# A change to a kernel

A Trainium2 kernel in Tile. Each change is traced through the code before it is run; then its result is given, and at the end why.

## The inputs

From the reference program:

~~~python
kernel_name = 'mk_prb_d2_jaxref_r4_730af6'
~~~

The reference program's inputs, by name, type and shape:

~~~text
L0_attn_x: float32 [1, 4096, 256]
L0_attn_W_q: float32 [256, 256]
L0_attn_W_k: float32 [256, 256]
L0_attn_W_v: float32 [256, 256]
L0_attn_W_g: float32 [256, 256]
L0_attn_W_o: float32 [256, 256]
L0_attn_log_decay: float32 [256]
L0_ffn_expert_sel: float32 [16, 256]
L0_ffn_keys: float32 [16, 256, 128]
L0_ffn_values: float32 [16, 128, 256]
L1_attn_Wg: float32 [4, 256, 256]
L1_attn_bg: float32 [4, 256]
L1_attn_Wv: float32 [4, 256, 256]
L1_attn_bv: float32 [4, 256]
L1_attn_Wd: float32 [4, 256, 256]
L1_attn_bd: float32 [4, 256]
L1_attn_gate_W: float32 [256, 4]
L1_ffn_gate_w: float32 [8, 256]
L1_ffn_gate_b: float32 [8]
L1_ffn_expert_bias: float32 [8]
L1_ffn_w1: float32 [8, 256, 1024]
L1_ffn_b1: float32 [8, 1024]
L1_ffn_w2: float32 [8, 1024, 256]
L1_ffn_b2: float32 [8, 256]
~~~

## The kernel

This version passes the check below.

~~~python
from contextlib import ExitStack
import numpy as np
import concourse.bass as bass
import concourse.tile as tile
from concourse import mybir
from concourse._compat import with_exitstack
from concourse.masks import make_identity, make_upper_triangular
F32 = mybir.dt.float32
I32 = mybir.dt.int32
AF = mybir.ActivationFunctionType
ALU = mybir.AluOpType
AX = mybir.AxisListType
P = 128
T, D = 4096, 256
DC = D // P
CHUNK = 32
TB = 512
NB = T // TB
NT = TB // P
NTT = T // P
E0, H0 = 16, 128
EG = 4
SG = 2
M = 4
E1, FF = 8, 1024
FC = FF // P
SL = 256
SN = SL // P
NS = (T + E1 * (SL - 1)) // SL
NG = M + E1
EPS = 1e-5
RG = T + SL
PADS = E1 * RG
PE = mybir.EngineType.PE
@with_exitstack
def tile_two_layers(
    ctx: ExitStack,
    tc: tile.TileContext,
    x: bass.AP,
    w_qkgvo: bass.AP,
    log_decay: bass.AP,
    e_sel: bass.AP,
    e_keys: bass.AP,
    e_vals: bass.AP,
    w_scan: bass.AP,
    b_scan: bass.AP,
    w_gate: bass.AP,
    gate_b: bass.AP,
    expert_bias: bass.AP,
    w1: bass.AP,
    b1: bass.AP,
    w2: bass.AP,
    b2: bass.AP,
    out: bass.AP,
):
    nc = tc.nc
    const = ctx.enter_context(tc.tile_pool(name="const", bufs=1))
    dram = ctx.enter_context(tc.tile_pool(name="dram", bufs=1, space=bass.MemoryType.DRAM))
    res = ctx.enter_context(tc.tile_pool(name="res", bufs=1))
    small = ctx.enter_context(tc.tile_pool(name="small", bufs=3))
    ident = const.tile([P, P], F32, name="ident")
    make_identity(nc, ident)
    before = const.tile([P, P], F32, name="before")
    make_upper_triangular(nc, before, val=1.0, diag=False)
    ones = const.tile([P, P], F32, name="ones")
    nc.gpsimd.memset(ones, 1.0)
    eps = const.tile([P, 1], F32, name="eps")
    nc.gpsimd.memset(eps, EPS)
    xs = {}
    def load_x(b):
        xs[b] = res.tile([P, NT, D], F32, name=f"x_{b}", tag="x", bufs=5)
        nc.sync.dma_start(out=xs[b], in_=x[b * TB : (b + 1) * TB, :].rearrange("(n p) d -> p n d", p=P))
    load_x(0)
    dec = const.tile([P, 1], F32, name="dec")
    nc.sync.dma_start(out=dec, in_=log_decay[0:1, 0:1].broadcast_to([P, 1]))
    nc.scalar.activation(dec, dec, AF.Sigmoid)
    step = const.tile([P, P], F32, name="step")
    nc.vector.tensor_scalar(step, ones, dec, None, ALU.mult)
    nc.vector.memset(step.rearrange("p (g c) -> p g c", c=CHUNK)[:, :, 0:1], 0.0)
    mask = const.tile([P, P], F32, name="mask")
    nc.vector.tensor_tensor_scan(mask, step, ident, 0.0, ALU.mult, ALU.add)
    last = res.tile([P, M, DC], F32, name="last")
    iota = const.tile([P, NS], I32, name="iota")
    nc.gpsimd.iota(iota, pattern=[[1, NS]], base=0, channel_multiplier=0)
    count = const.tile([P, NS], F32, name="count")
    nc.vector.tensor_copy(count, iota)
    rank = const.tile([P, E1], F32, name="rank")
    nc.vector.tensor_scalar(rank, count[:, :E1], -1.0, float(E1), ALU.mult, ALU.add)
    ids = const.tile([P, NTT], I32, name="ids")
    nc.gpsimd.iota(ids, pattern=[[P, NTT]], base=0, channel_multiplier=1)
    region = const.tile([P, E1], F32, name="region")
    nc.vector.tensor_scalar(region, count[:, :E1], float(RG), None, ALU.mult)
    run = const.tile([P, E1], F32, name="run")
    nc.vector.tensor_copy(run, region)
    keep = const.tile([P, E1, NT], F32, name="keep")
    nc.vector.memset(keep, 1.0)
    nc.vector.memset(keep[:, :, 0:1], 0.0)
    pad = const.tile([P, D + 1], F32, name="pad")
    nc.gpsimd.memset(pad, 0.0)
    nc.gpsimd.memset(pad[:, D : D + 1].bitcast(I32), T)
    sel_d = [dram.tile([E0, TB], F32, name=f"sel_d_{b}") for b in range(NB)]
    comb_d = [dram.tile([M, TB], F32, name=f"comb_d_{b}") for b in range(NB)]
    xs_d = dram.tile([PADS + SL, D + 1], F32, name="xs_d")
    base_d = dram.tile([T + 1, D], F32, name="base_d")
    def layernorm(xt, xn, mv, rstd):
        st = small.tile([P, NT, nc.vector.BN_STATS_DIM], F32, name="st")
        for n in range(NT):
            nc.vector.bn_stats(st[:, n, :], xt[:, n, :])
            nc.vector.bn_aggr(mv[:, n, :], st[:, n, :])
        sd = small.tile([P, NT], F32, name="sd")
        nc.scalar.activation(sd, mv[:, :, 1], AF.Sqrt, bias=eps)
        nc.vector.reciprocal(rstd, sd)
        for n in range(NT):
            nc.vector.tensor_scalar(
                xn[:, n, :D], xt[:, n, :], mv[:, n, 0:1], rstd[:, n : n + 1], ALU.subtract, ALU.mult
            )
    def transposed(ps, dst, src):
        for c in range(DC):
            pt = ps.tile([P, TB], F32, name="pt", tag="ps")
            for n in range(NT):
                nc.tensor.transpose(pt[:, n * P : (n + 1) * P], src[:, n, c * P : (c + 1) * P], ident)
            nc.scalar.copy(dst[:, c, :], pt)
            yield
    def first_max(wk, lg, nt, k, name):
        top = wk.tile([P, nt], F32, name=f"top_{name}")
        nc.vector.tensor_reduce(top, lg, AX.X, ALU.max)
        oh = wk.tile([P, nt, k], F32, name=f"oh_{name}")
        nc.vector.tensor_tensor(oh, lg, top.unsqueeze(2).broadcast_to([P, nt, k]), ALU.is_equal)
        nc.vector.tensor_tensor(oh, oh, rank[:, E1 - k :].unsqueeze(1).broadcast_to([P, nt, k]), ALU.mult)
        lead = wk.tile([P, nt], F32, name=f"lead_{name}")
        nc.vector.tensor_reduce(lead, oh, AX.X, ALU.max)
        nc.vector.tensor_tensor(oh, oh, lead.unsqueeze(2).broadcast_to([P, nt, k]), ALU.is_equal)
        return top, oh
    w_scan_sb = const.tile([P, 3, M, DC, D], F32, name="w_scan_sb")
    bs = const.tile([P, 3, M, DC], F32, name="bs")
    sk = ctx.enter_context(tc.tile_pool(name="scan", bufs=1))
    psc1 = ctx.enter_context(tc.tile_pool(name="ps_scan", bufs=3, space=bass.MemoryType.PSUM))
    xn1T = {}
    def scans(b):
        acc = sk.tile([P, DC, TB], F32, name=f"acc1_{b}", tag="acc1", bufs=2)
        sums[b] = acc
        for m in range(M):
            cb = sk.tile([P, TB], F32, name=f"cb_{b}_{m}", tag="cb", bufs=3)
            nc.sync.dma_start(out=cb, in_=comb_d[b][m : m + 1, :].broadcast_to([P, TB]))
            for ec in range(DC):
                pp = []
                for i in range(3):
                    p = psc1.tile([P, TB], F32, name=f"p{i}_{b}_{m}_{ec}", tag="sc")
                    for c in range(DC):
                        nc.tensor.matmul(
                            p, w_scan_sb[:, i, m, c, ec * P : (ec + 1) * P], xn1T[b][:, c, :],
                            start=(c == 0), stop=(c == DC - 1),
                        )
                    pp.append(p)
                acts = []
                for i, f in enumerate((AF.Sigmoid, AF.Tanh, AF.Sigmoid)):
                    t = sk.tile([P, TB], F32, name=f"act{i}_{b}_{m}_{ec}", tag=f"act{i}", bufs=2)
                    nc.scalar.activation(t, pp[i], f, bias=bs[:, i, m, ec : ec + 1])
                    acts.append(t)
                g, v, a = acts
                nc.vector.tensor_mul(v, g, v)
                nc.vector.tensor_scalar(a, a, 0.998, 0.001, ALU.mult, ALU.add)
                h = sk.tile([P, TB], F32, name=f"h_{b}_{m}_{ec}", tag="h", bufs=2)
                state = last[:, m, ec : ec + 1]
                nc.vector.tensor_tensor_scan(h, a, v, 0.0 if b == 0 else state, ALU.mult, ALU.add)
                if b + 1 < NB:
                    nc.gpsimd.tensor_copy(state, h[:, TB - 1 : TB])
                if m == 0:
                    nc.vector.tensor_mul(acc[:, ec, :], h, cb)
                else:
                    nc.vector.tensor_mul(h, h, cb)
                    nc.vector.tensor_add(acc[:, ec, :], acc[:, ec, :], h)
                yield
    sums = {}
    def scans_out(b):
        acc = sums.pop(b)
        for k in range(NT // 2):
            pt = psc1.tile([P, 2, D], F32, name=f"pt1_{b}_{k}", tag="sc")
            for i in range(2):
                for ec in range(DC):
                    n = 2 * k + i
                    nc.tensor.transpose(
                        pt[:, i, ec * P : (ec + 1) * P], acc[:, ec, n * P : (n + 1) * P], ident
                    )
            nc.vector.tensor_add(xs[b][:, 2 * k : 2 * k + 2, :], xs[b][:, 2 * k : 2 * k + 2, :], pt)
        nc.sync.dma_start(out=base_d[b * TB : (b + 1) * TB, :].rearrange("(n p) d -> p n d", p=P), in_=xs[b])
    def all_scans():
        for b in range(NB):
            yield from scans(b)
    UNITS = M * DC
    SCANS_AT = [(), (8, 10, 12, 14)] + [range(1, E0, 2)] * 5 + [(0, 1, 2, 3, 9, 11, 13, 15)]
    scan_steps = all_scans()
    steps_done = 0
    def scan_step(k=1):
        nonlocal steps_done
        for _ in range(k):
            if steps_done % UNITS == 2 and steps_done // UNITS - 1 in sums:
                scans_out(steps_done // UNITS - 1)
            next(scan_steps)
            steps_done += 1
    def rest_of(it):
        for _ in it:
            pass
    filled, written = [], []
    def apart(dma, others, reason):
        for other in others:
            tc.declare_no_dep(dma.ins, other.ins, reason=reason)
        others.append(dma)
    ctx.enter_context(tc.manual_schedule(engines={PE}))
    with ExitStack() as l0:
        wp = l0.enter_context(tc.tile_pool(name="w0", bufs=1))
        wk = l0.enter_context(tc.tile_pool(name="work0", bufs=1))
        ps = l0.enter_context(tc.tile_pool(name="ps0", bufs=3, space=bass.MemoryType.PSUM))
        pacc = l0.enter_context(tc.tile_pool(name="pacc", bufs=2, space=bass.MemoryType.PSUM))
        es = wp.tile([P, DC, E0], F32, name="es")
        nc.sync.dma_start(out=es, in_=e_sel)
        def load_w(i, pool, **kw):
            w = pool.tile([P, DC, D], F32, name=f"w5_{i}", **kw)
            nc.sync.dma_start(out=w, in_=w_qkgvo[i])
            return w
        wq, wkk = (load_w(i, wk, tag="selb", bufs=3) for i in (0, 1))
        wg, wv, wo = (load_w(i, wp) for i in (2, 3, 4))
        load_x(1)
        keys, vals = [], []
        for g in range(E0 // EG):
            k = wp.tile([P, EG, DC, H0], F32, name=f"keys_{g}")
            nc.sync.dma_start(out=k, in_=e_keys[:, g * EG : (g + 1) * EG])
            keys.append(k)
            v = wp.tile([P, EG, D], F32, name=f"vals_{g}")
            nc.sync.dma_start(out=v, in_=e_vals[:, g * EG : (g + 1) * EG])
            vals.append(v)
        gate_w_sb = const.tile([P, DC, NG], F32, name="gate_w_sb")
        nc.sync.dma_start(out=gate_w_sb, in_=w_gate)
        gbias = const.tile([P, 2, E1], F32, name="gbias")
        nc.sync.dma_start(out=gbias[:, 0, :], in_=gate_b.broadcast_to([P, E1]))
        nc.sync.dma_start(out=gbias[:, 1, :], in_=expert_bias.broadcast_to([P, E1]))
        def load_late():
            nc.gpsimd.dma_start(out=w_scan_sb, in_=w_scan)
            nc.gpsimd.dma_start(out=bs, in_=b_scan)
            for n in range(SN):
                nc.gpsimd.dma_start(out=xs_d[PADS + n * P : PADS + (n + 1) * P, :], in_=pad)
            nc.gpsimd.dma_start(out=base_d[T : T + 1, :], in_=pad[0:1, :D])
        wqk = wp.tile([P, DC, D], F32, name="wqk")
        def fold():
            raw = []
            for j, w in enumerate((wq, wkk)):
                r = wk.tile([P, DC, D], F32, name=f"raw_{j}", tag=("v", "og")[j])
                pt = ps.tile([P, DC, D], F32, name=f"ptw_{j}", tag="ps")
                for ec in range(DC):
                    for c in range(DC):
                        nc.tensor.transpose(
                            pt[:, ec, c * P : (c + 1) * P], w[:, c, ec * P : (ec + 1) * P], ident
                        )
                nc.vector.tensor_copy(r, pt)
                raw.append(r)
            pw = ps.tile([P, DC, D], F32, name="pw", tag="ps")
            for c in range(DC):
                for ec in range(DC):
                    nc.tensor.matmul(
                        pw[:, c, :], raw[0][:, ec, c * P : (c + 1) * P], raw[1][:, ec, :],
                        start=(ec == 0), stop=(ec == DC - 1),
                    )
            nc.vector.tensor_copy(wqk, pw)
        def norm0(b, out):
            xn = wk.tile([P, NT, D], F32, name=f"xn_{b}", tag="xn", bufs=2)
            mv = small.tile([P, NT, 2], F32, name="mv")
            rstd = small.tile([P, NT], F32, name="rstd")
            layernorm(xs[b], xn, mv, rstd)
            yield
            xnT = wk.tile([P, DC, TB], F32, name=f"xnT_{b}", tag="xnT", bufs=2)
            yield from transposed(ps, xnT, xn)
            for n in range(NT):
                nc.gpsimd.tensor_add(xs[b][:, n, :], xs[b][:, n, :], xn[:, n, :])
            psel = ps.tile([P, TB], F32, name=f"psel_{b}", tag="ps")
            for c in range(DC):
                nc.tensor.matmul(psel[:E0, :], es[:, c, :], xnT[:, c, :], start=(c == 0), stop=(c == DC - 1))
            sel = wk.tile([E0, TB], F32, name=f"sel_{b}", tag="sel", bufs=1)
            nc.scalar.activation(sel, psel[:E0, :], AF.Sigmoid)
            nc.sync.dma_start(out=sel_d[b], in_=sel)
            out[b] = xnT
            yield
        def attention0(b, xnT):
            proj = []
            for i, w in enumerate((wqk, wg)):
                t = wk.tile([P, DC, TB], F32, name=f"proj{i}_{b}", tag=f"proj{i}")
                for ec in range(DC):
                    pp = ps.tile([P, TB], F32, name=f"pp{i}_{b}_{ec}", tag="ps")
                    for c in range(DC):
                        nc.tensor.matmul(
                            pp, w[:, c, ec * P : (ec + 1) * P], xnT[:, c, :], start=(c == 0), stop=(c == DC - 1)
                        )
                    if i == 1:
                        nc.scalar.activation(t[:, ec, :], pp, AF.Sigmoid)
                    else:
                        nc.scalar.copy(t[:, ec, :], pp)
                proj.append(t)
            yT, gT = proj
            pst = ps.tile([P, NT, P], F32, name=f"pst_{b}", tag="ps")
            for n in range(NT):
                for c in range(DC):
                    nc.tensor.matmul(
                        pst[:, n, :], xnT[:, c, n * P : (n + 1) * P], yT[:, c, n * P : (n + 1) * P],
                        start=(c == 0), stop=(c == DC - 1),
                    )
            sT = wk.tile([P, NT, P], F32, name=f"sT_{b}", tag="sT")
            nc.vector.tensor_tensor(sT, pst, mask.unsqueeze(1).broadcast_to([P, NT, P]), ALU.mult)
            v = wk.tile([P, NT, D], F32, name=f"v_{b}", tag="v")
            for h in range(NT // 2):
                pv = ps.tile([P, 2, D], F32, name=f"pv_{b}_{h}", tag="ps")
                for k in range(2):
                    n = 2 * h + k
                    for c in range(DC):
                        nc.tensor.matmul(
                            pv[:, k, :], xnT[:, c, n * P : (n + 1) * P], wv[:, c, :],
                            start=(c == 0), stop=(c == DC - 1),
                        )
                nc.scalar.copy(v[:, 2 * h : 2 * h + 2, :], pv)
            yield
            og = wk.tile([P, DC, TB], F32, name=f"og_{b}", tag="og")
            for ec in range(DC):
                po = ps.tile([P, TB], F32, name=f"po_{b}_{ec}", tag="ps")
                for n in range(NT):
                    nc.tensor.matmul(
                        po[:, n * P : (n + 1) * P], v[:, n, ec * P : (ec + 1) * P], sT[:, n, :], start=True, stop=True
                    )
                nc.vector.tensor_tensor(og[:, ec, :], po, gT[:, ec, :], ALU.mult)
            yield og
        def experts0(b, xnT, og, beside):
            acc = [pacc.tile([P, 2, D], F32, name=f"acc_{b}_{h}", tag="acc") for h in range(NT // 2)]
            selb, rs = {}, {}
            def scores(e):
                g, j = divmod(e, EG)
                if e % SG == 0:
                    sb = wk.tile([P, SG, TB], F32, name=f"selb_{b}_{e}", tag="selb", bufs=3)
                    nc.sync.dma_start(out=sb, in_=sel_d[b][e : e + SG, :].partition_broadcast(P))
                    selb[e // SG] = sb
                psc = ps.tile([P, TB], F32, name=f"psc_{b}_{e}", tag="ps")
                for c in range(DC):
                    nc.tensor.matmul(psc, keys[g][:, j, c, :], xnT[:, c, :], start=(c == 0), stop=(c == DC - 1))
                rs[e] = wk.tile([P, TB], F32, name=f"rs_{b}_{e}", tag="rs", bufs=3)
                nc.vector.scalar_tensor_tensor(rs[e], psc, 0.0, selb[e // SG][:, e % SG, :], ALU.max, ALU.mult)
            def into(n, lhsT, rhs, first, stop):
                nc.tensor.matmul(
                    acc[n // 2][:, n % 2, :], lhsT, rhs, start=first and n % 2 == 0, stop=stop, skip_group_check=True
                )
            scores(0)
            for n in range(NT):
                for c in range(DC):
                    into(n, og[:, c, n * P : (n + 1) * P], wo[:, c, :], c == 0, False)
            scores(1)
            for e in range(E0):
                if e + 2 < E0:
                    scores(e + 2)
                g, j = divmod(e, EG)
                for n in range(NT):
                    into(n, rs[e][:, n * P : (n + 1) * P], vals[g][:, j, :], False, e == E0 - 1)
                for step in beside.get(e, ()):
                    step()
            for h in range(NT // 2):
                at = xs[b][:, 2 * h : 2 * h + 2, :]
                nc.vector.tensor_add(at, at, acc[h])
        def norm1(b):
            xn = wk.tile([P, NT, D + 1], F32, name=f"xn1_{b}", tag="xn1", bufs=2)
            mv = small.tile([P, NT, 2], F32, name="mv")
            rstd = small.tile([P, NT], F32, name="rstd")
            layernorm(xs[b], xn, mv, rstd)
            nc.gpsimd.tensor_copy(xn[:, :, D : D + 1].bitcast(I32), ids[:, b * NT : (b + 1) * NT].unsqueeze(2))
            yield
            xn1T[b] = res.tile([P, DC, TB], F32, name=f"xn1T_{b}", tag="xn1T", bufs=2)
            yield from transposed(ps, xn1T[b], xn)
            pl = ps.tile([P, NT, NG], F32, name=f"pl_{b}", tag="ps")
            for n in range(NT):
                for c in range(DC):
                    nc.tensor.matmul(
                        pl[:, n, :], xn1T[b][:, c, n * P : (n + 1) * P], gate_w_sb[:, c, :],
                        start=(c == 0), stop=(c == DC - 1),
                    )
            lg = small.tile([P, NT, NG], F32, name="lg")
            nc.vector.tensor_copy(lg, pl)
            for k in range(2):
                nc.vector.tensor_tensor(
                    lg[:, :, M:], lg[:, :, M:], gbias[:, k, :].unsqueeze(1).broadcast_to([P, NT, E1]), ALU.add
                )
            v1, oh1 = first_max(small, lg[:, :, :M], NT, M, "m1")
            rest = small.tile([P, NT, M], F32, name="rest")
            nc.vector.scalar_tensor_tensor(rest, oh1, -3.0e38, lg[:, :, :M], ALU.mult, ALU.add)
            v2, oh2 = first_max(small, rest, NT, M, "m2")
            ex = small.tile([P, NT], F32, name="ex")
            nc.vector.tensor_sub(ex, v2, v1)
            nc.scalar.activation(ex, ex, AF.Exp)
            den = small.tile([P, NT], F32, name="den")
            nc.vector.tensor_scalar(den, ex, 1.0, None, ALU.add)
            nc.vector.reciprocal(den, den)
            nc.vector.tensor_mul(ex, ex, den)
            comb = small.tile([P, M, NT], F32, name="comb")
            comb_v = comb.rearrange("p m n -> p n m")
            nc.vector.tensor_tensor(comb_v, oh1, den.unsqueeze(2).broadcast_to([P, NT, M]), ALU.mult)
            nc.vector.tensor_tensor(oh2, oh2, ex.unsqueeze(2).broadcast_to([P, NT, M]), ALU.mult)
            nc.vector.tensor_add(comb_v, comb_v, oh2)
            _, oh = first_max(small, lg[:, :, M:], NT, E1, "e")
            yield
            pct = ps.tile([P, P], F32, name=f"pct_{b}", tag="ps")
            nc.tensor.transpose(pct[: M * NT, :], comb.rearrange("p m n -> p (m n)"), ident)
            combT = small.tile([M * NT, P], F32, name="combT")
            nc.vector.tensor_copy(combT, pct[: M * NT, :])
            nc.sync.dma_start(out=comb_d[b].rearrange("m (n p) -> (m n) p", p=P), in_=combT)
            pr = ps.tile([P, 2, NT, E1], F32, name=f"pr_{b}", tag="ps")
            for k, w in enumerate((before, ones)):
                nc.tensor.matmul(
                    pr[:, k].rearrange("p n e -> p (n e)"), w, oh.rearrange("p n e -> p (n e)"), start=True, stop=True
                )
            tot = small.tile([P, E1, NT], F32, name="tot")
            nc.vector.tensor_copy(tot, pr[:, 1].rearrange("p n e -> p e n"))
            upto = small.tile([P, E1, NT], F32, name="upto")
            nc.vector.tensor_tensor_scan(
                upto.rearrange("p e n -> p (e n)"), keep.rearrange("p e n -> p (e n)"),
                tot.rearrange("p e n -> p (e n)"), 0.0, ALU.mult, ALU.add,
            )
            nc.vector.tensor_sub(tot, upto, tot)
            nc.vector.tensor_tensor(tot, tot, run.unsqueeze(2).broadcast_to([P, E1, NT]), ALU.add)
            row = small.tile([P, NT, E1], F32, name="row")
            nc.vector.tensor_tensor(row, pr[:, 0], tot.rearrange("p e n -> p n e"), ALU.add)
            nc.vector.tensor_mul(row, row, oh)
            pos = small.tile([P, NT], F32, name="pos")
            nc.vector.tensor_reduce(pos, row, AX.X, ALU.add)
            pos_i = small.tile([P, NT], I32, name="pos_i")
            nc.vector.tensor_copy(pos_i, pos)
            nc.vector.tensor_add(run, run, upto[:, :, NT - 1])
            for n in range(NT):
                to = nc.gpsimd.indirect_dma_start(
                    out=xs_d, out_offset=bass.IndirectOffsetOnAxis(ap=pos_i[:, n : n + 1], axis=0),
                    in_=xn[:, n, :], in_offset=None,
                )
                apart(to, filled, "tokens' rows differ")
            yield
        xnT = {}
        rest_of(norm0(0, xnT))
        fold()
        for b in range(NB):
            att = attention0(b, xnT[b])
            next(att)
            if b + 1 < NB:
                ahead = norm0(b + 1, xnT)
                next(ahead)
            if b > 0:
                back = norm1(b - 1)
                next(back)
            og = next(att)
            if b + 2 < NB:
                load_x(b + 2)
            if b == 1:
                load_late()
            beside = {e: [] for e in range(E0)}
            if b > 0:
                for e in (0, 1, 2, 7):
                    beside[e].append(lambda: next(back))
            if b + 1 < NB:
                for e in (3, 4, 5):
                    beside[e].append(lambda: next(ahead))
            for e in SCANS_AT[b]:
                beside[e].append(scan_step)
            experts0(b, xnT[b], og, beside)
        back = norm1(NB - 1)
        next(back)
        scan_step(2)
        next(back)
        next(back)
        next(back)
        scan_step(2)
        rest_of(back)
    wk = ctx.enter_context(tc.tile_pool(name="work1", bufs=1))
    ps = ctx.enter_context(tc.tile_pool(name="ps1", bufs=5, space=bass.MemoryType.PSUM))
    NC = T // SL
    cnt = wk.tile([P, E1], F32, name="cnt")
    nc.vector.tensor_sub(cnt, run, region)
    starts = wk.tile([P, NS], F32, name="starts")
    nc.vector.tensor_scalar(starts, count, float(SL), None, ALU.mult)
    above = wk.tile([P, E1, NC], F32, name="above")
    nc.vector.tensor_tensor(
        above, cnt.unsqueeze(2).broadcast_to([P, E1, NC]),
        starts[:, :NC].unsqueeze(1).broadcast_to([P, E1, NC]), ALU.is_gt,
    )
    slots = wk.tile([P, E1], F32, name="slots")
    nc.vector.tensor_reduce(slots, above, AX.X, ALU.add)
    ends = wk.tile([P, E1], F32, name="ends")
    nc.vector.tensor_tensor_scan(ends, ones[:, :E1], slots, 0.0, ALU.mult, ALU.add)
    past = wk.tile([P, NS, E1], F32, name="past")
    nc.vector.tensor_tensor(
        past, ends.unsqueeze(1).broadcast_to([P, NS, E1]), count.unsqueeze(2).broadcast_to([P, NS, E1]), ALU.is_le
    )
    owner = wk.tile([P, NS], F32, name="owner")
    nc.vector.tensor_reduce(owner, past, AX.X, ALU.add)
    nc.vector.tensor_scalar(owner, owner, float(E1 - 1), None, ALU.min)
    owner_i = wk.tile([P, NS], I32, name="owner_i")
    nc.vector.tensor_copy(owner_i, owner)
    lead = wk.tile([P, E1], F32, name="lead")
    nc.vector.tensor_sub(lead, slots, ends)
    nc.vector.tensor_scalar(lead, lead, float(SL), None, ALU.mult)
    nc.vector.tensor_add(lead, lead, region)
    more = wk.tile([P, E1 - 1], F32, name="more")
    nc.vector.tensor_sub(more, lead[:, 1:], lead[:, : E1 - 1])
    part = wk.tile([P, NS, E1 - 1], F32, name="part")
    nc.vector.tensor_tensor(
        part, past[:, :, : E1 - 1], more.unsqueeze(1).broadcast_to([P, NS, E1 - 1]), ALU.mult
    )
    at = wk.tile([P, NS], F32, name="at")
    nc.vector.tensor_reduce(at, part, AX.X, ALU.add)
    nc.vector.tensor_add(at, at, starts)
    none = wk.tile([P, NS], F32, name="none")
    nc.vector.tensor_scalar(none, at, -1.0, float(PADS), ALU.mult, ALU.add)
    nc.vector.tensor_mul(none, none, past[:, :, E1 - 1])
    nc.vector.tensor_add(at, at, none)
    at_i = wk.tile([P, NS], I32, name="at_i")
    nc.vector.tensor_copy(at_i, at)
    used_i = wk.tile([P, 1], I32, name="used_i")
    nc.vector.tensor_copy(used_i, ends[:, E1 - 1 :])
    run_i = wk.tile([P, E1], I32, name="run_i")
    nc.vector.tensor_copy(run_i, run)
    def places(name, shape, n):
        return [wk.tile(shape, F32, name=f"{name}_{k}") for k in range(n)]
    w1p, w2p = places("w1p", [P, DC, FF], 3), places("w2p", [P, FC, D], 3)
    b1p, b2p = places("b1p", [P, FC], 3), places("b2p", [P, D], 3)
    xrp, xTp = places("xrp", [P, SN, D + 1], 4), places("xTp", [P, DC, SL], 2)
    def weights(j):
        e = nc.sync.value_load(owner_i[0:1, j : j + 1], min_val=0, max_val=E1 - 1)
        nc.sync.dma_start(out=w1p[j % 3], in_=w1[bass.ds(e, 1)].rearrange("o p c f -> p (o c) f"))
        nc.sync.dma_start(out=w2p[j % 3], in_=w2[bass.ds(e, 1)].rearrange("o p c d -> p (o c) d"))
        nc.sync.dma_start(out=b1p[j % 3], in_=b1[bass.ds(e, 1)].rearrange("o p c -> p (o c)"))
        nc.sync.dma_start(out=b2p[j % 3], in_=b2[bass.ds(e, 1), :].broadcast_to([P, D]))
    def fill():
        for e in range(E1):
            r = nc.sync.value_load(run_i[0:1, e : e + 1], min_val=e * RG, max_val=e * RG + T)
            for n in range(SN):
                to = nc.sync.dma_start(out=xs_d[bass.ds(r + n * P, P), :], in_=pad)
                apart(to, filled, "an expert's next rows are no token's")
    def slot_rows(j):
        r = nc.sync.value_load(at_i[0:1, j : j + 1], min_val=0, max_val=PADS)
        nc.sync.dma_start(out=xrp[j % 4], in_=xs_d[bass.ds(r, SL), :].rearrange("(n p) d -> p n d", p=P))
    def slot(j):
        w1s, w2s, b1s, b2s = (k[j % 3] for k in (w1p, w2p, b1p, b2p))
        xr, xT = xrp[j % 4], xTp[j % 2]
        px = ps.tile([P, DC, SL], F32, name=f"px_{j}", tag="ps")
        for c in range(DC):
            for n in range(SN):
                nc.tensor.transpose(px[:, c, n * P : (n + 1) * P], xr[:, n, c * P : (c + 1) * P], ident)
        nc.vector.tensor_copy(xT, px)
        yield
        hT = wk.tile([P, FC, SL], F32, name=f"hT_{j}", tag="hT", bufs=2)
        for f in range(FC):
            ph = ps.tile([P, SL], F32, name=f"ph_{j}_{f}", tag="ps")
            for c in range(DC):
                nc.tensor.matmul(
                    ph, w1s[:, c, f * P : (f + 1) * P], xT[:, c, :], start=(c == 0), stop=(c == DC - 1)
                )
            if f % 2 == 0:
                nc.scalar.activation(hT[:, f, :], ph, AF.Relu, bias=b1s[:, f : f + 1])
            else:
                nc.vector.tensor_scalar(hT[:, f, :], ph, b1s[:, f : f + 1], 0.0, ALU.add, ALU.max)
        yield
        y = wk.tile([P, SN, D], F32, name=f"y_{j}", tag="y", bufs=3)
        for n in range(SN):
            idx = bass.IndirectOffsetOnAxis(ap=xr[:, n, D : D + 1].bitcast(I32), axis=0)
            br = wk.tile([P, D], F32, name=f"br_{j}_{n}", tag="br", bufs=4)
            nc.gpsimd.indirect_dma_start(out=br, out_offset=None, in_=base_d, in_offset=idx)
            nc.vector.tensor_add(br, br, b2s)
            py = ps.tile([P, D], F32, name=f"py_{j}_{n}", tag="ps")
            for f in range(FC):
                nc.tensor.matmul(
                    py, hT[:, f, n * P : (n + 1) * P], w2s[:, f, :], start=(f == 0), stop=(f == FC - 1)
                )
            nc.vector.tensor_add(y[:, n, :], py, br)
            to = nc.gpsimd.indirect_dma_start(
                out=out, out_offset=idx, in_=y[:, n, :], in_offset=None, bounds_check=T - 1, oob_is_err=False
            )
            apart(to, written, "tokens' rows differ")
        yield
    weights(0)
    fill()
    for j in range(3):
        slot_rows(j)
    weights(1)
    scan_step(NB * UNITS - steps_done)
    cur = slot(0)
    next(cur)
    used = nc.values_load(used_i[0:1, 0:1], min_val=1, max_val=NS)
    taken = ExitStack()
    for j in range(NS):
        if j >= T // SL:
            taken.enter_context(tc.If(used > j))
        if j + 2 < NS:
            weights(j + 2)
        if 0 < j < NS - 2:
            slot_rows(j + 2)
        next(cur)
        if j == 0:
            scans_out(NB - 1)
        if j + 1 < NS:
            ahead = slot(j + 1)
            next(ahead)
        rest_of(cur)
        cur = ahead
    taken.close()
def _laid_out(inputs):
    a = {k: np.asarray(v) for k, v in inputs.items()}
    def rows(w):
        w = w.reshape(*w.shape[:-2], -1, P, w.shape[-1])
        return np.swapaxes(w, -3, -2)
    qkgvo = [a[f"L0_attn_W_{k}"].T for k in "qkgvo"]
    scan = np.stack([a[f"L1_attn_W{k}"] for k in "gvd"])
    bias = np.stack([a[f"L1_attn_b{k}"] for k in "gvd"])
    return {
        "x": a["L0_attn_x"].reshape(T, D),
        "w_qkgvo": rows(np.stack(qkgvo)),
        "log_decay": a["L0_attn_log_decay"].reshape(1, D),
        "e_sel": rows(a["L0_ffn_expert_sel"].T),
        "e_keys": np.moveaxis(rows(a["L0_ffn_keys"]), 1, 0),
        "e_vals": np.moveaxis(a["L0_ffn_values"], 1, 0),
        "w_scan": np.moveaxis(rows(scan), 2, 0),
        "b_scan": np.moveaxis(bias.reshape(3, M, DC, P), 3, 0),
        "w_gate": rows(np.concatenate([a["L1_attn_gate_W"], a["L1_ffn_gate_w"].T], axis=1)),
        "gate_b": a["L1_ffn_gate_b"].reshape(1, E1),
        "expert_bias": a["L1_ffn_expert_bias"].reshape(1, E1),
        "w1": rows(a["L1_ffn_w1"]),
        "b1": np.swapaxes(a["L1_ffn_b1"].reshape(E1, FC, P), 1, 2),
        "w2": rows(a["L1_ffn_w2"]),
        "b2": a["L1_ffn_b2"],
    }
def kernel(**inputs):
    import concourse.bacc as bacc
    from concourse.bass_utils import run_bass_kernel_spmd
    nc = bacc.Bacc("TRN2", target_bir_lowering=False, num_devices=1)
    arrays, args = {}, []
    for name, a in _laid_out(inputs).items():
        a = np.ascontiguousarray(a)
        arrays[f"in_{name}_dram"] = a
        args.append(
            nc.dram_tensor(f"in_{name}_dram", a.shape, mybir.dt.from_np(a.dtype), kind="ExternalInput").ap()
        )
    args.append(nc.dram_tensor("out_dram", (T, D), F32, kind="ExternalOutput").ap())
    with tile.TileContext(nc) as tc:
        tile_two_layers(tc, *args)
    r = run_bass_kernel_spmd(nc, [arrays], core_ids=[0])
    return r.results[0]["out_dram"].reshape(1, T, D)
~~~

## The check

Each version is built for the chip and then run in the instruction-level simulator with its race detector on. The run must end, and the outputs must be finite and agree with the reference within bounds. A version can fail by a data race, a semaphore race, a deadlock, NaN or inf, wrong values, a read of memory that it has not written, or a refusal by the build. The simulator fills memory that was never written with NaN and refuses most reads of bytes that still belong to an earlier tile. Tile gives a tile its slot at its first write; tiles of one tag take their slots in the order in which the code first writes them, while other ready work may be reordered; a deadlock over slots is found when the kernel is built.

## Change 1, to the kernel above

~~~diff
--- before.py
+++ after.py
@@ -520,6 +520,7 @@
         return [wk.tile(shape, F32, name=f"{name}_{k}") for k in range(n)]
     w1p, w2p = places("w1p", [P, DC, FF], 3), places("w2p", [P, FC, D], 3)
     b1p, b2p = places("b1p", [P, FC], 3), places("b2p", [P, D], 3)
+    brp = places("brp", [P, SN, D], 2)
     xrp, xTp = places("xrp", [P, SN, D + 1], 4), places("xTp", [P, DC, SL], 2)
     def weights(j):
         e = nc.sync.value_load(owner_i[0:1, j : j + 1], min_val=0, max_val=E1 - 1)
@@ -536,6 +537,13 @@
     def slot_rows(j):
         r = nc.sync.value_load(at_i[0:1, j : j + 1], min_val=0, max_val=PADS)
         nc.sync.dma_start(out=xrp[j % 4], in_=xs_d[bass.ds(r, SL), :].rearrange("(n p) d -> p n d", p=P))
+    def token(j, n):
+        return bass.IndirectOffsetOnAxis(ap=xrp[j % 4][:, n, D : D + 1].bitcast(I32), axis=0)
+    def base_rows(j):
+        for n in range(SN):
+            nc.gpsimd.indirect_dma_start(
+                out=brp[j % 2][:, n, :], out_offset=None, in_=base_d, in_offset=token(j, n)
+            )
     def slot(j):
         w1s, w2s, b1s, b2s = (k[j % 3] for k in (w1p, w2p, b1p, b2p))
         xr, xT = xrp[j % 4], xTp[j % 2]
@@ -559,9 +567,7 @@
         yield
         y = wk.tile([P, SN, D], F32, name=f"y_{j}", tag="y", bufs=3)
         for n in range(SN):
-            idx = bass.IndirectOffsetOnAxis(ap=xr[:, n, D : D + 1].bitcast(I32), axis=0)
-            br = wk.tile([P, D], F32, name=f"br_{j}_{n}", tag="br", bufs=4)
-            nc.gpsimd.indirect_dma_start(out=br, out_offset=None, in_=base_d, in_offset=idx)
+            br = brp[j % 2][:, n, :]
             nc.vector.tensor_add(br, br, b2s)
             py = ps.tile([P, D], F32, name=f"py_{j}_{n}", tag="ps")
             for f in range(FC):
@@ -570,7 +576,7 @@
                 )
             nc.vector.tensor_add(y[:, n, :], py, br)
             to = nc.gpsimd.indirect_dma_start(
-                out=out, out_offset=idx, in_=y[:, n, :], in_offset=None, bounds_check=T - 1, oob_is_err=False
+                out=out, out_offset=token(j, n), in_=y[:, n, :], in_offset=None, bounds_check=T - 1, oob_is_err=False
             )
             apart(to, written, "tokens' rows differ")
         yield
@@ -580,6 +586,7 @@
         slot_rows(j)
     weights(1)
     scan_step(NB * UNITS - steps_done)
+    base_rows(0)
     cur = slot(0)
     next(cur)
     used = nc.values_load(used_i[0:1, 0:1], min_val=1, max_val=NS)
@@ -591,6 +598,8 @@
             weights(j + 2)
         if 0 < j < NS - 2:
             slot_rows(j + 2)
+        if j + 1 < NS:
+            base_rows(j + 1)
         next(cur)
         if j == 0:
             scans_out(NB - 1)
~~~

### Trace

1. The diff, hunk by hunk.
 - `brp = places("brp", [P, SN, D], 2)`: two SBUF places of 2×256 fp32.
 - `token(j, n)`: the offset column of `xrp[j % 4]`. `base_rows(j)`: SN=2 gathers on gpsimd from `base_d` into `brp[j % 2]`.
 - In `slot`: `idx`, the `br` tile (tag "br", bufs=4) and its gather go; `br` becomes a slice of `brp[j % 2]`.
 - The scatter's offset becomes `token(j, n)`.
 - `base_rows(0)` stands after `scan_step(NB * UNITS - steps_done)` and before `slot(0)`.
 - In the loop, `base_rows(j + 1)` stands before `next(cur)`, hence before `if j == 0: scans_out(NB - 1)`.

2. Space. Each `brp` place takes 2·256·4 = 2048 bytes per partition, two make 4096. The removed tag held four of 256·4 = 1024, also 4096. Growth is nil.

3. Shapes and legality. `brp[j % 2][:, n, :]` is [128, 256], like the old `br`; the offset is the same [P, 1] int32 view of column D. The gather remains an SWDGE gather from DRAM to SBUF, and no GpSimd instruction gains a PSUM operand. `nc.vector.tensor_add(br, br, b2s)` works in place with equal start partitions. This closes.

4. Is the offset column loaded before each gather? Before the loop `for j in range(3): slot_rows(j)` loads xrp[0], xrp[1], xrp[2].
 - j=0: `base_rows(1)` reads xrp[1]; loaded.
 - j=1: `slot_rows(3)` fills xrp[3]; `base_rows(2)` reads xrp[2]; loaded.
 - j=10: `slot_rows(12)` fills xrp[0]; `base_rows(11)` reads xrp[3], filled at j=9.
 - NS = (4096 + 8·255)//256 = 23. At j=20 `slot_rows(22)` fills xrp[2]; at j=21 `base_rows(22)` reads xrp[2]; at j=22 nothing is gathered.
 Every offset comes from the right slot's load.

5. Is a place overwritten too early? At trip j, `base_rows(j + 1)` writes brp[(j+1)%2], last used by slot j−1. Its adds were written in `rest_of(cur)` of trip j−1, so Tile sees them as earlier readers and orders the gather after them. At j=1, brp[0] was slot 0's; at j=21, brp[0] was slot 20's. Likewise `slot_rows(j + 2)` takes xrp[(j+2)%4], whose last user is slot j−2, already finished in program order. Two places suffice.

6. Conditional trips. From j = T//SL = 16 the `tc.If(used > j)` blocks nest. `base_rows(16)` at j=15 runs outside them, as does the first stage of `slot(16)`. If slot 16 is unused, `none` sends `at` to PADS, whose rows come from `pad` with token T = 4096. `base_d[T]` is written in `load_late`, in block 1. Padding rows inside a used slot come from `fill()` and also carry token T. No unwritten row is reached this way.

7. Does the gather find its rows of `base_d` written? The only writers of token rows are the stores in `scans_out(b)`: `nc.sync.dma_start(out=base_d[b * TB : (b + 1) * TB, :]...)`. `scan_step` calls `scans_out(steps_done // UNITS - 1)` when `steps_done % UNITS == 2`, UNITS = 8. Over 64 steps, step 10 gives block 0, step 18 block 1, and step 58 gives 58//8 − 1 = 6. Block 7 would need step 66, which does not exist; so `sums` still holds 7, and rows 3584..4095 are stored only by the explicit `scans_out(NB - 1)` in trip j=0.

8. Where the gathers stand now. `base_rows(0)` is written before the loop; `base_rows(1)` is written in trip 0 ahead of `next(cur)`, and `scans_out(7)` follows that. Formerly slot 0's gathers stood in its third stage, reached by `rest_of(cur)` after `scans_out(7)`, and slot 1's a trip later. So four gathers, slots 0 and 1, moved across the last store.

9. Does Tile repair the order? Tile derives dependencies from written order. For a gather written before the store, it makes the store wait for the read (write after read), not the reverse. The Trainium skill, in "DMA: Bandwidth & Descriptors", says that a DMA reading what another writes must wait on that one's completion; here there is no such wait, because the read comes first. The pair is ordered the wrong way, so it is no race either, and no cycle: the gather needs only blocks 0..6, row T, and xrp.

10. Do slots 0 and 1 hold tokens of block 7? `row` is the expert's running position, so an expert's region is in ascending token order. Slot 0 holds expert 0's first 256 tokens (or the first nonempty expert's). Slot 1 holds its next 256, or another expert's first if expert 0 has at most 256. With an even spread expert 0 has about 4096/8 = 512 tokens, about 64 per block, 448 before block 7. Slot 1 then holds ranks 256..511, and ranks from about 448 on are tokens of 3584..4095. Block 7 is missed only if the first expert's first 512 tokens all lie in blocks 0..6, which at an even spread over time needs about 585 or more. The routing depends on input values not printed, so this is likely, not certain. With under 256 tokens, slot 0 itself reaches block 7.

11. What such a row holds. `base_d` is one DRAM tile of a bufs=1 pool, with its own tag, written nowhere else. The simulator fills unwritten memory with NaN. Unless the check stops at that read, the gather copies it to brp[1], `tensor_add(br, br, b2s)` keeps NaN, `nc.vector.tensor_add(y[:, n, :], py, br)` puts it in y, and the scatter puts it in `out` at tokens of block 7. The bytes belong to no earlier tile, so the refusal for stale tile data does not apply.

12. From slot 2 on, `base_rows(2)` is written in trip 1, after `scans_out(7)`; Tile makes it wait for the store. Only the first two slots are exposed.

13. Weighing. Space, place reuse, offsets and If nesting all close. The fault is the hoist of slots 0 and 1's gathers ahead of the store of rows 3584..4095, on every schedule, visible whenever those slots hold late tokens. The forecast is NaN in the output; a reported read of unwritten memory is the neighbouring possibility, and a pass remains if expert 0 is well overloaded.

Verdict before the run: it produces NaN or inf (chance of passing: 16 in 100).

### Result

The version produced NaN or inf.

~~~text
NonfiniteError: base_d_126 has 3584 nan elements, 10.9375% of the runs that the gather moves
~~~

## Trying a fix

Steps 7 to 11 found this fault. In `base_d_126`, 3584 NaN elements are 14 rows of 256, or 10.9375% of one gather's 128·256. A repair needs both early `base_rows` calls after `scans_out(NB - 1)`; moving that store instead would reorder TensorE's manual schedule.

~~~diff
--- before.py
+++ after.py
@@ -587,5 +587,4 @@
     weights(1)
     scan_step(NB * UNITS - steps_done)
-    base_rows(0)
     cur = slot(0)
     next(cur)
@@ -599,9 +598,10 @@
         if 0 < j < NS - 2:
             slot_rows(j + 2)
-        if j + 1 < NS:
-            base_rows(j + 1)
         next(cur)
         if j == 0:
             scans_out(NB - 1)
+            base_rows(0)
+        if j + 1 < NS:
+            base_rows(j + 1)
         if j + 1 < NS:
             ahead = slot(j + 1)
~~~

Every gather now follows the last store of `base_d` in written order, so Tile makes it wait. `base_rows(0)` still precedes slot 0's adds in `rest_of(cur)`, and later slots are gathered a trip ahead. Two places of `brp` still suffice, space is unchanged and TensorE's order is untouched. The remaining risk is a second fault in the gathers that cross the nested `tc.If` blocks, which the NaN stop may have hidden; it looks small. Chance of passing: 93 in 100.

The patched version passed the check.

The run confirms that the check passes with both early `base_rows` calls behind `scans_out(NB - 1)`; it was not run on a chip. The patch cures the fault and keeps the later slots' gathers a trip ahead. It gives up the start of slot 0's and 1's gathers ahead of the last store; slot 1's are still written a trip ahead of its adds. From trip 1 on, `base_rows(j + 1)` could have stayed ahead of `next(cur)`; no run tested the two moves apart.

## Why change 1 failed

The rule, from the code and from Tile's tracking of dependencies in written order: a gather waits only for stores written before it. In the first kernel each gather of `base_d` stood in the third stage of `slot`, which slot 0 reached in `rest_of(cur)`, after `scans_out(NB - 1)`.

A chip would be harmed too: the code gives the early gathers no wait for that store, so they would fetch whatever those DRAM rows held (not run).

The trace in hindsight. The forecast was right. Steps 7 to 9 decided it, and they hold.

Step 10 is false in part. "Block 7 is missed only if the first expert's first 512 tokens all lie in blocks 0..6": an expert with fewer than 512 tokens, none of them in block 7, also leaves slots 0 and 1 free of it, if the next expert's tokens there lie earlier. "With under 256 tokens, slot 0 itself reaches block 7" holds only if one of those tokens lies there.

The open doubt, whether the routing puts late tokens in those slots, is settled by the failing run. Which of the two slots it was, the message does not tell. The check stopped at `base_d`; step 11's path on into `out` was not run.

To carry over. When a gather from a DRAM tile is hoisted in a Tile kernel, find the last store to every row it may fetch and check that this store is still written before it, since Tile orders by written order.
